# A change to a kernel

A Trainium2 kernel in raw Bass. Each change is traced through the code before it is run; then its result is given, and at the end why.

## The inputs

The reference program's inputs, by name, type and shape:

~~~text
L0_attn_x: float32 [8, 256, 128]
L0_attn_Wq: float32 [128, 128]
L0_attn_bq: float32 [128]
L0_attn_Wk: float32 [128, 128]
L0_attn_bk: float32 [128]
L0_attn_Wv: float32 [128, 128]
L0_attn_bv: float32 [128]
L0_attn_Wo: float32 [128, 128]
L0_attn_bo: float32 [128]
L0_ffn_Wr: float32 [128, 8]
L0_ffn_br: float32 [8]
L0_ffn_W1: float32 [8, 128, 512]
L0_ffn_b1: float32 [8, 512]
L0_ffn_g1: float32 [8, 512]
L0_ffn_be1: float32 [8, 512]
L0_ffn_W2: float32 [8, 512, 128]
L0_ffn_b2: float32 [8, 128]
L0_ffn_g2: float32 [8, 128]
L0_ffn_be2: float32 [8, 128]
L0_c: float32 [8, 128]
L0_wmod: float32 [128, 768]
~~~

## The kernel

This version passes the check below. Parts that the changes do not touch are left out, as marked.

~~~python
import numpy as np
import concourse.bass as bass
from concourse import mybir
from contextlib import ExitStack
F32 = mybir.dt.float32
BF16 = mybir.dt.bfloat16
I32 = mybir.dt.int32
U32 = mybir.dt.uint32
# ... lines 9 to 15 stand in the diff
E, F = 8, 512
TOP = 2
C = S // P
NT = B * C
G = 4
BG = B // G
TG = NT // G
# ... lines 23 to 33 stand in the diff
U = 6
FIRST = U + (NS - 1) % U
ROUNDS = (NS - FIRST) // U
LOOPED = FIRST + ROUNDS * U
NR = NS // U + 1
RW = U + 2
NE = NR * U + U
K_ID, K_TRI, K_INV, K_FWD = 0, P, 2 * P, 2 * P + C * S
K_HM = K_FWD + C * NF
K_IOTA = K_HM + H
K_LT = K_IOTA + E
# ... lines 45 to 52 stand in the diff
B_G1 = B_BV + 1
B_BE1 = B_G1 + E * FC
B_B1 = B_BE1 + E * FC
B_N = B_B1 + E * F // P
def constants():
    c = np.zeros((P, K_N), np.float64)
    c[:, K_ID:K_ID + P] = np.eye(P)
    c[:, K_TRI:K_TRI + P] = np.triu(np.ones((P, P)), 1)
    k, n = np.arange(P)[:, None], np.arange(S)[None, :]
    turn = 2 * np.pi * ((k * n) % S) / S
    sign = 1.0 - 2.0 * (np.arange(S) % 2)
    inv = np.stack([2 * np.cos(turn) / S, 2 * np.sin(turn) / S])
    inv[0, 0] = 1.0 / S
    inv[1, 0] = sign / S
    c[:, K_INV:K_INV + 2 * S] = inv.transpose(1, 0, 2).reshape(P, 2 * S)
    fwd = np.zeros((S, NF))
    fwd[:, :P] = np.cos(turn).T
    fwd[:, P:2 * P] = np.sin(turn).T
    fwd[:, P] = sign
    fwd[:DK, S:] = np.eye(DK)
    c[:, K_FWD:K_FWD + C * NF] = fwd.reshape(C, P, NF).transpose(1, 0, 2).reshape(P, C * NF)
    c[:, K_HM:K_HM + H] = np.arange(P)[:, None] // DK == np.arange(H)[None]
    c[:, K_IOTA:K_IOTA + E] = E - np.arange(E)
    c[:, K_LT:K_LT + E * E] = np.tril(np.ones((E, E)), -1).reshape(-1)
# ... lines 77 to 89 stand in the diff
            return ctx.enter_context(nc.sbuf_tensor(name, shape, dt))
        def sem(name):
            return ctx.enter_context(nc.semaphore(name))
        cst = sb("cst", [P, K_N])
        ident = cst[:, K_ID:K_ID + P]
        inv = cst[:, K_INV:K_INV + 2 * S].rearrange("p (r n) -> p r n", r=2)
        fwd = cst[:, K_FWD:K_FWD + C * NF].rearrange("p (c n) -> p c n", c=C)
        headmask = cst[:, K_HM:K_HM + H]
        iota = cst[:, K_IOTA:K_IOTA + E]
        below = cst[:, K_LT:K_LT + E * E].rearrange("p (a b) -> p a b", a=E)
# ... lines 100 to 106 stand in the diff
        pa = sb("pa", [P, A_N])
        cT, wm = pa[:, A_C:A_C + B], pa[:, A_MOD:A_MOD + 6 * D]
# ... lines 109 to 116 left out
        brb = sb("brb", [P, E])
        w1 = sb("w1", [P, E, F])
        w2 = sb("w2", [P, E * FC, D])
        g2b = sb("g2b", [P, E, D])
        be2b = sb("be2b", [P, E, D])
# ... lines 122 to 127 left out
        b2p = sb("b2p", [3, E * D], BF16)
        ones = sb("ones", [P, P])
# ... lines 130 to 136 stand in the diff
        rowt = sb("rowt", [B, 2, 3, D])
        MB = sb("MB", [P, B, 5, D])
        st = sb("st", [P, NT, 6])
        mv = sb("mv", [P, NT, 2])
        sd = sb("sd", [P, NT])
        rs = sb("rs", [P, NT])
        HF = sb("HF", [P, B, NF])
        QK = sb("QK", [P, B, 2, 2 * D])
        TT = sb("TT", [P, 2, BG, 2, D])
        AD = sb("AD", [P, B, 2, D])
# ... lines 147 to 153 left out
        flag = sb("flag", [1, 1], I32)
        work = sb("work", [P, 1, S])
        top = sb("top", [P, 8])
# ... lines 157 to 163 stand in the diff
        eq = sb("eq", [P, NT, TOP, E])
# ... lines 165 to 191 stand in the diff
        hmv = sb("hmv", [P, U, 4])
        yst = sb("yst", [P, U, 6])
        ymv = sb("ymv", [P, U, 4])
# ... lines 195 to 205 stand in the diff
        mod_mm, mod_rows, mod_T = sem("mod_mm"), sem("mod_rows"), sem("mod_T")
        var1, std1, norm1 = sem("var1"), sem("std1"), sem("norm1")
        hf_mm, hf_cp, hf_ok = sem("hf_mm"), sem("hf_cp"), sem("hf_ok")
        qk_mm, qk_cp, qk_dc = sem("qk_mm"), sem("qk_cp"), sem("qk_dc")
        prod, dcfix = sem("prod"), sem("dcfix")
        corr, maxed, exped, topped = sem("corr"), sem("maxed"), sem("exped"), sem("topped")
# ... lines 212 to 228 stand in the diff
        f_gate, f_sum, f_gb, f_out, s_out = sem("f_gate"), sem("f_sum"), sem("f_gb"), sem("f_out"), sem("s_out")
        class Steps:
            def __init__(self, eng, s):
                self.eng, self.sem, self.n = eng, s, 0
            def mark(self, ins):
                self.n += 1
                ins.then_inc(self.sem, 1)
# ... lines 236 to 241 stand in the diff
            me.then(eng.tensor_copy(parts[:, 1, :], rest[:, 0, :]))
            me.then(eng.tensor_tensor(rest[:, 1, :], rest[:, 0, :], parts[:, 1, :], ALU.subtract))
# ... lines 244 to 267 stand in the diff
            def load_x(g):
                sp.dma_start(X[:, g * TG:(g + 1) * TG, :], x_v[:, g * TG:(g + 1) * TG, :]).then_inc(s_x[g], 16)
            load_x(0)
            sp.dma_start(pa[:, :], packa).then_inc(s_pa, 16)
            sp.dma_start(cst[:, :], const).then_inc(s_cst, 16)
            load_x(1)
            sp.dma_start(bo8[:, :], bo.rearrange("(a n) -> a n", a=1).broadcast_to([B, D])).then_inc(s_bo, 16)
            sp.dma_start(pb[:, :], packb).then_inc(s_pb, 16)
            sp.dma_start(rp[:, :], rowpack).then_inc(s_rp, 16)
# ... lines 277 to 283 stand in the diff
            sp.wait_ge(s_modw, 16)
            for n, (k0, k1_) in enumerate(((0, 2), (2, 5))):
                sp.dma_start(MB[:, :, k0:k1_, :], modrows[:, k0:k1_, :].rearrange("(a b) k d -> a b k d", a=1)
                             .broadcast_to([P, B, k1_ - k0, D])).then_inc(s_modr[n], 16)
            sp.dma_start(w1[:, :, :], W1.rearrange("e d f -> d e f")).then_inc(s_w1, 16)
# ... lines 289 to 324 stand in the diff
                for k in range(TOP):
                    sp.dma_start(Y[:, k, g * TG:(g + 1) * TG, :],
                                 results[k * T + g * TG * P:k * T + (g + 1) * TG * P, :]
# ... lines 328 to 333 left out
        def _(gp):
# ... lines 335 to 339 left out
            gp.wait_ge(s_cst, 16)
            me.mark(gp.tensor_copy(trib[:, :], cst[:, K_TRI:K_TRI + P]))
            gp.wait_ge(s_rp, 16)
# ... lines 343 to 351 stand in the diff
                gp.tensor_tensor(v, v, bqk.rearrange("p (a n) -> p a n", a=1).broadcast_to([1, BG, 2 * D]),
                                 ALU.add).then_inc(qk_dc, 1)
            gp.wait_ge(v_cp, 1)
# ... lines 355 to 357 left out
            gp.wait_ge(s_modr[0], 16)
            for b in range(B):
                if b % BG == 0:
# ... lines 361 to 395 stand in the diff
                    gp.tensor_tensor(Y[:, 0, b * C:(b + 1) * C, :], Y[:, 0, b * C:(b + 1) * C, :],
                                     MB[:, b, 4:5, :].broadcast_to([P, C, D]), ALU.mult).then_inc(f_gb, 1)
        @block.scalar
        def _(ac):
# ... lines 400 to 429 left out
                  accum_out=Z[:, b:b + 1]).then_inc(exped, 1)
            def std_second(g):
# ... lines 432 to 439 stand in the diff
                ac.wait_ge(be_mm, 2)
                for i in range(n * E * FC // 2, (n + 1) * E * FC // 2):
                    last = a(w2[:, i, :], w2[:, i, :], ACT.Copy, scale=g1c[:, i:i + 1])
                last.then_inc(w2_ok, 1)
# ... lines 444 to 452 stand in the diff
                h, w, z = (u - 1) % U, (u - 2) % U, (u - 3) % U
                if late or 2 <= t < NS + 2:
                    ac.wait_ge(l_rT, t - 1)
                    nc.scalar.copy(rT[:, w % V, :, :].rearrange("p c t -> p (c t)"), ps[:, 2 + w % 2, :]).then_inc(l_rTc, 1)
                if late or 1 <= t <= NS:
                    ac.wait_ge(l_hvar, t)
                    a(hmv[:, h, 2:3], hmv[:, h, 1:2], ACT.Sqrt, bias=eps[:, :]).then_inc(l_hstd, 1)
                if late or t < NS:
                    ac.wait_ge(l_h, t + 1)
                    a(r[:, u % V, :], ps[:, u % 2, :], ACT.Relu).then_inc(l_relu, 1)
                if late or t < NS - 1:
                    turn_rows(t + 1, (u + 1) % U)
                if late or 3 <= t < NS + 3:
                    ac.wait_ge(l_yvar, t - 2)
                    a(ymv[:, z, 2:3], ymv[:, z, 1:2], ACT.Sqrt, bias=eps[:, :]).then_inc(l_ystd, 1)
                if late or 2 <= t < NS + 2:
                    ac.wait_ge(l_y, t - 1)
                    a(yr[:, w, :], ps[:, 4 + w % 2, 0:D], ACT.Relu).then_inc(l_yrelu, 1)
            def turn_rows(t, u):
# ... lines 472 to 479 stand in the diff
                a(Y[:, 1, t, :], Y[:, 1, t, :], ACT.Copy, scale=gate[:, 1, t:t + 1]).then_inc(f_gate, 1)
        @block.vector
        def _(ve):
# ... lines 483 to 579 left out
            def second_norm(g):
                t0, t1 = g * TG, (g + 1) * TG
                ve.wait_ge(o_mm, g + 1)
                ve.wait_ge(xga_ok, (g + 1) * BG)
                me.then(v.tensor_tensor(x1[:, t0:t1, :].rearrange("p t d -> p (t d)"),
                                        xga[:, t0:t1, :].rearrange("p t d -> p (t d)"), ps[:, 4 + g, :], ALU.add))
                for t in range(t0, t1):
                    me.mark(v.bn_stats(st[:, t, :], x1[:, t, :]))
                ve.wait_ge(dve, me.n)
                for t in range(t0, t1):
                    last = v.bn_aggr(mv[:, t, :], st[:, t, :])
                last.then_inc(var2, 1)
# ... lines 592 to 635 stand in the diff
            corr_max(0)
            product(3)
# ... lines 638 to 640 left out
            divide(0)
            overflow()
# ... lines 643 to 680 stand in the diff
            v.tensor_tensor(gate[:, 1, :], ed[:, :], gate[:, 0, :], ALU.mult).then_inc(gates_ok, 1)
            ve.wait_ge(be_mm, 2)
            ve.wait_ge(s_rp, 16)
# ... lines 684 to 687 left out
            def step(t, u, turn, expert):
                late = not isinstance(t, int)
# ... lines 690 to 706 left out
                    ve.wait_ge(l_relu, t + 1)
                    v.bn_stats(hst[:, u, :], r[:, u % V, :]).then_inc(l_hst, 1)
# ... lines 709 to 729 stand in the diff
                if b % BG == BG - 1:
                    ins.then_inc(f_out, 1)
            for b in range(B):
                for t in range(b * C, (b + 1) * C):
                    ve.wait_ge(f_gate, t + 1)
                    last = v.scalar_tensor_tensor(Y[:, 0, t, :], Y[:, 0, t, :], gate[:, 0, t:t + 1], Y[:, 1, t, :], ALU.mult, ALU.add)
# ... lines 736 to 740 left out
        def _(pe):
            mm = nc.tensor.matmul
            tr = nc.tensor.transpose
# ... lines 744 to 781 left out
            def be1_w2(n):
                pe.wait_ge(s_w2, 16)
                pe.wait_ge(qk_cp, B)
                for e in range(n * 4, n * 4 + 4):
                    for c in range(FC):
                        ins = mm(ps[0:1, 2 + n, (e % 4) * D:(e % 4 + 1) * D], be1c[:, e * FC + c:e * FC + c + 1],
                                 w2[:, e * FC + c, :], start=c == 0, stop=c == FC - 1)
                ins.then_inc(be_mm, 1)
            def v_wo(h):
                for b in range(h * BH, (h + 1) * BH):
                    ins = mm(ps[:, h, (b % 4) * D:(b % 4 + 1) * D], BD[:, b, :, :].rearrange("p h i -> p (h i)"), wo,
# ... lines 793 to 797 left out
            def attention_out(g):
                for i in range(g * TG, (g + 1) * TG):
                    b, c = i // C, i % C
                    ins = mm(ps[:, 4 + g, (i % TG) * D:(i % TG + 1) * D], srt[:, b, c * P:(c + 1) * P], MM[:, b, :],
                             start=True, stop=True)
                ins.then_inc(o_mm, 1)
# ... lines 804 to 825 stand in the diff
            correlate(3)
# ... lines 827 to 835 left out
            pe.wait_ge(m_ok, B)
# ... lines 837 to 854 stand in the diff
            def turn_rows(t, u, turn):
                pe.wait_ge(s_xg[u], turn * 16 + 16)
                tr(ps[:, 6 + u % 2, 0:P], XG[:, u, 0:D], ident).then_inc(l_xT, 1)
            def step(t, u, turn, expert):
                late = not isinstance(t, int)
# ... lines 860 to 865 left out
                if has_y:
                    pe.wait_ge(l_rn, t - 1)
                    for c in range(FC):
                        ins = tr(ps[:, 2 + w % 2, c * P:(c + 1) * P], r[:, w % V, c * P:(c + 1) * P], ident)
# ... lines 870 to 879 left out
                if has_y:
# ... lines 881 to 888 left out
                    for c in range(FC):
                        ins = mm(o, rT[:, w % V, c, :], w2[:, bass.ds(ey * FC + c, 1), :].rearrange("p a d -> p (a d)"),
# ... lines 891 to 904 stand in the diff
        "packb": np.concatenate([a["Wq"], a["Wk"], a["Wv"], a["Wo"], a["Wr"], a["bv"][:, None], a["g1"].reshape(E * FC, P).T,
# ... lines 906 to 919 stand in the diff
~~~

## The check

Each version is built for the chip and then run in the instruction-level simulator with its race detector on. The run must end, and the outputs must be finite and agree with the reference within bounds. A version can fail by a data race, a semaphore race, a deadlock, NaN or inf, wrong values, a read of memory that it has not written, or a refusal by the build. The simulator fills memory that was never written with NaN and refuses most reads of bytes that still belong to an earlier tile. The race detector takes semaphore waits and drains, with what follows from them, as order. Queue order serves between TensorE's matmuls and transposes, except in the row-tile case below; on another engine it does not order a compute instruction's write after an earlier compute instruction's read, whatever the distance. It also counts as data races, when nothing orders them, two engines on one PSUM bank and 32-partition quadrant, reads included; two matmuls from different row tiles of one tiling mode into one bank and quadrant; and two Pool instructions in which different Q7 cores both read or both write the same 16 partitions, the cores being counted from each operand's start partition. A wait on an engine's compute instruction covers its earlier compute instructions. Most reads of SBUF or PSUM bytes last written under another tensor's name are refused, padding included.

## Change 1, to the kernel above

~~~diff
--- before.py
+++ after.py
@@ -9,7 +9,7 @@
 ALU = mybir.AluOpType
 ACT = mybir.ActivationFunctionType
 AX = mybir.AxisListType.X
-TENSOR, POOL = mybir.EngineType.PE, mybir.EngineType.Pool
+TENSOR, VECTOR = mybir.EngineType.PE, mybir.EngineType.DVE
 P = 128
 B, S, D = 8, 256, 128
 H, DK = 16, 8
@@ -23,11 +23,7 @@
 T = B * S
 FC = F // P
 EPS = 1e-5
-NS_MIN = TOP * T // P
 NS = (TOP * T + E * (P - 1)) // P
-ND = NS - NS_MIN
-RS = T + P
-W = D + 1
 NF = S + DK
 HALF = 2
 BH = B // HALF
@@ -45,8 +41,11 @@
 K_Q = K_LT + E * E
 K_S = K_Q + T // P
 K_M0 = K_S + NE
-K_RS = K_M0 + 1
-K_N = K_RS + E
+K_P1 = K_M0 + 1
+K_ROW = K_P1 + 1
+K_J = K_ROW + P
+K_SP = K_J + NT * TOP
+K_N = K_SP + NS
 A_C, A_MOD, A_N = 0, B, B + 6 * D
 B_QK, B_V, B_O, B_R = 0, 2 * D, 3 * D, 4 * D
 B_BV = B_R + E
@@ -77,13 +76,12 @@
     c[:, K_Q:K_Q + T // P] = P * np.arange(T // P)
     c[:, K_S:K_S + NE] = np.arange(NE)
     c[:, K_M0] = np.arange(P) != 0
-    c[:, K_RS:K_RS + E] = RS * np.arange(E)
-    i = np.arange(TOP * NT)[None, :]
-    dest = i * P + np.arange(P)[:, None]
-    unused = np.zeros(((E + ND) * P, W), np.float32)
-    unused[:, D] = (TOP * T + np.arange((E + ND) * P)).astype(np.int32).view(np.float32)
-    return c.astype(np.float32), dest.astype(np.int32), unused
-def build(nc, x, packa, packb, rowpack, bo, br, W1, W2, g2, be2, const, dest, unused, out, modrows, pairs, results):
+    c[:, K_P1] = 1 + np.arange(P)
+    c[:, K_ROW:K_ROW + P] = np.arange(P)
+    c[:, K_J:K_J + NT * TOP] = P * (np.arange(NT)[:, None] + NT * np.arange(TOP)[None]).reshape(-1)
+    c[:, K_SP:K_SP + NS] = TOP * T + P * np.arange(NS)[None, :] + np.arange(P)[:, None] + 1
+    return c.astype(np.float32)
+def build(nc, x, packa, packb, rowpack, bo, br, W1, W2, g2, be2, const, out, modrows, hrows, results):
     ctx = ExitStack()
     with ctx:
         def sb(name, shape, dt=F32):
@@ -100,7 +98,10 @@
         q128 = cst[:, K_Q:K_Q + T // P]
         siota = cst[:, K_S:K_S + NE]
         not0 = cst[:, K_M0:K_M0 + 1]
-        dst = sb("dst", [P, TOP * NT], I32)
+        plus1 = cst[:, K_P1:K_P1 + 1]
+        row128 = cst[:, K_ROW:K_ROW + P]
+        pairtile = cst[:, K_J:K_J + NT * TOP].rearrange("p (t k) -> p t k", k=TOP)
+        spare = cst[:, K_SP:K_SP + NS]
         X = sb("X", [P, NT, D])
         xn = sb("xn", [P, NT, D])
         xga = sb("xga", [P, NT, D])
@@ -130,7 +131,7 @@
         onesb = sb("onesb", [P, P], BF16)
         trib = sb("trib", [P, P], BF16)
         eps = sb("eps", [P, 1])
-        warm = sb("warm", [P, 1])
+        warm, zero = sb("warm", [P, 1]), sb("zero", [P, 1], U32)
         sg = sb("sg", [P, 4, B])
         modT = sb("modT", [P, 2, B])
         rows = sb("rows", [B, 5, D])
@@ -157,7 +158,7 @@
         VT = sb("VT", [P, B, DK])
         BD = sb("BD", [P, B, H, DK])
         MM = sb("MM", [P, B, D])
-        R = sb("R", [P, TOP, NT, W])
+        H2 = sb("H2", [P, NT, D])
         h2T = X[:, :, :]
         lgb = sb("lgb", [P, NT, E])
         lead = sb("lead", [P, NT, 8])
@@ -165,27 +166,35 @@
         sc2, score, posb = (sb(n, [P, NT, E]) for n in ("sc2", "score", "posb"))
         best = sb("best", [P, NT, 8])
         hot = sb("hot", [P, NT, TOP, E])
-        at = sb("at", [P, NT, TOP, E])
+        at = sb("at", [P, 2, NT, TOP, E])
+        place, first = sb("place", [P, NT, TOP]), sb("first", [P, NT, TOP])
+        placei, rowi = sb("placei", [P, NT, TOP], I32), sb("rowi", [P, NT, TOP], I32)
+        rowf, rest, tile = (sb(n, [P, NT, TOP]) for n in ("rowf", "rest", "tile"))
+        onerow = xn[:, :, :].rearrange("p t d -> p (t d)").bitcast(BF16).rearrange("p (j n) -> p j n", j=NT * TOP)
+        onetile = HF[:, :, :].rearrange("p b n -> p (b n)")[:, 0:NT * TOP * NS // 2].bitcast(BF16).rearrange(
+            "p (j n) -> p j n", j=NT * TOP)
+        pairid = X[:, :, :].rearrange("p t d -> p (t d)").bitcast(BF16)[:, 0:NT * TOP * 2 * NS].rearrange(
+            "p (j c n) -> p j c n", j=NT * TOP, c=2)
+        tw = sb("tw", [P, 4, NS])
+        token = sb("token", [P, NE], U32)
+        into = sb("into", [P, NE], U32)
         dm, ed, e1 = (sb(n, [P, NT]) for n in ("dm", "ed", "e1"))
         gate = sb("gate", [P, TOP, NT])
         Mb = sb("Mb", [P, NT, E], BF16)
         nt = sb("nt", [P, 4, E])
         cmpq = sb("cmpq", [P, E, T // P])
         cmpl = sb("cmpl", [P, E, E])
-        cmps = sb("cmps", [1, 2, NE, E])
-        es = sb("es", [1, 5, NE])
+        cmps = sb("cmps", [1, NE, E])
+        es = sb("es", [1, 2, NE])
         etab = sb("etab", [1, NR, RW], I32)
-        rowtab = sb("rowtab", [1, NE], I32)
-        padf = sb("padf", [1, E])
-        padtab = sb("padtab", [1, E], I32)
-        slots = sb("slots", [P, NT, TOP], U32)
-        XG = sb("XG", [P, U, W])
+        etab3 = sb("etab3", [1, NR, RW], I32)
+        XG = sb("XG", [P, U, D])
         V = 3
         reuse = QK[:, :, :, :].rearrange("p b c n -> p (b c n)")
         r = reuse[:, 0:V * F].rearrange("p (u n) -> p u n", u=V)
         rT = reuse[:, V * F:2 * V * F].rearrange("p (u c n) -> p u c n", u=V, c=FC)
         xT = reuse[:, 2 * V * F:2 * V * F + V * P].rearrange("p (u n) -> p u n", u=V)
-        meta = sb("meta", [P, U, 1])
+        src, meta = sb("src", [P, U], U32), sb("meta", [P, U], U32)
         yr = TT[:, :, :, :, :].rearrange("p r b c d -> p (r b c d)")[:, 0:U * D].rearrange("p (u d) -> p u d", u=U)
         yo = AD[:, :, :, :].rearrange("p b c n -> p (b c n)")[:, 0:U * D].rearrange("p (u d) -> p u d", u=U)
         hst = sb("hst", [P, U, 6])
@@ -195,11 +204,11 @@
         Y = QK[:, :, :, :].rearrange("p b c n -> p (b c n)").rearrange("p (k t d) -> p k t d", k=TOP, t=NT)
         x1 = xga
         ps = ctx.enter_context(nc.psum_tensor("ps", [P, 8, 512], F32))
-        s_cst, s_pa, s_pb, s_rp, s_bo, s_br, s_dst = (sem(n) for n in ("s_cst", "s_pa", "s_pb", "s_rp", "s_bo", "s_br", "s_dst"))
+        s_cst, s_pa, s_pb, s_rp, s_bo, s_br = (sem(n) for n in ("s_cst", "s_pa", "s_pb", "s_rp", "s_bo", "s_br"))
         s_x = [sem(f"s_x{g}") for g in range(G)]
         s_w1, s_w2, s_g2, s_b1r = sem("s_w1"), sem("s_w2"), sem("s_g2"), sem("s_b1r")
         s_modw, s_modr = sem("s_modw"), [sem(f"s_modr{n}") for n in range(2)]
-        s_dummy, s_padded = sem("s_dummy"), sem("s_padded")
+        s_h = sem("s_h")
         dve, act, pool = sem("dve"), sem("act"), sem("pool")
         ready = sem("ready")
         silu_ex, silu = sem("silu_ex"), sem("silu")
@@ -212,17 +221,19 @@
         ovf_in, ovf_mm, sorted_ = sem("ovf_in"), sem("ovf_mm"), sem("sorted_")
         v_mm, v_cp, bd_ok, m_mm, m_ok = sem("v_mm"), sem("v_cp"), sem("bd_ok"), sem("m_mm"), sem("m_ok")
         o_mm, xga_ok, x1_ok = sem("o_mm"), sem("xga_ok"), sem("x1_ok")
-        var2, std2, h2_ok, h2_copied, h2t_mm, h2t_cp = sem("var2"), sem("std2"), sem("h2_ok"), sem("h2_copied"), sem("h2t_mm"), sem("h2t_cp")
+        var2, std2, h2_ok, h2t_mm, h2t_cp = sem("var2"), sem("std2"), sem("h2_ok"), sem("h2t_mm"), sem("h2t_cp")
         lg_mm, lg_in, lg_ex, mask_ok, pos_mm = sem("lg_mm"), sem("lg_in"), sem("lg_ex"), sem("mask_ok"), sem("pos_mm")
-        gates_ok, slots_ok, cnt_mm, pads_ok, etab_ok, sent = sem("gates_ok"), sem("slots_ok"), sem("cnt_mm"), sem("pads_ok"), sem("etab_ok"), sem("sent")
+        gates_ok, rows_ok, tiles_ok, id_ok = sem("gates_ok"), sem("rows_ok"), sem("tiles_ok"), sem("id_ok")
+        onerow_ok, tab_mm, token_ok, into_ok, etab_ok = (sem(n) for n in (
+            "onerow_ok", "tab_mm", "token_ok", "into_ok", "etab_ok"))
         be_mm, b2_ok, w2_ok, b1_split, b2_split = sem("be_mm"), sem("b2_ok"), sem("w2_ok"), sem("b1_split"), sem("b2_split")
         s_b2w, s_b2r = sem("s_b2w"), sem("s_b2r")
         s_xg = [sem(f"s_xg{u}") for u in range(U)]
         l_xT, l_xTc, l_h, l_relu = sem("l_xT"), sem("l_xTc"), sem("l_h"), sem("l_relu")
         l_hst, l_hvar, l_hstd, l_hrs, l_rn = sem("l_hst"), sem("l_hvar"), sem("l_hstd"), sem("l_hrs"), sem("l_rn")
         l_rT, l_rTc, l_y, l_yrelu = sem("l_rT"), sem("l_rTc"), sem("l_y"), sem("l_yrelu")
-        l_yst, l_yvar, l_ystd, l_yrs, l_yn = sem("l_yst"), sem("l_yvar"), sem("l_ystd"), sem("l_yrs"), sem("l_yn")
-        l_meta = sem("l_meta")
+        l_yst, l_yvar, l_ystd, l_yrs = sem("l_yst"), sem("l_yvar"), sem("l_ystd"), sem("l_yrs")
+        l_src = sem("l_src")
         l_yg, l_yb = sem("l_yg"), sem("l_yb")
         s_res = [sem(f"s_res{u}") for u in range(U)]
         s_y = [sem(f"s_y{g}") for g in range(G)]
@@ -236,6 +247,7 @@
             def then(self, ins):
                 self.mark(ins)
                 self.eng.wait_ge(self.sem, self.n)
+        JP = 4
         def split(eng, me, whole, parts, rest):
             me.then(eng.tensor_copy(parts[:, 0, :], whole))
             me.then(eng.tensor_tensor(rest[:, 0, :], whole, parts[:, 0, :], ALU.subtract))
@@ -244,24 +256,25 @@
             return eng.tensor_copy(parts[:, 2, :], rest[:, 1, :])
         x_v = x.rearrange("b (c p) d -> p (b c) d", p=P)
         out_v = out.rearrange("b (c p) d -> p (b c) d", p=P)
-        def tiles(eng, step, lag, kind=None):
-            def row(n, t0):
+        def tiles(eng, step, more, kind=None, back=0):
+            table, origin = (etab3, U - 1) if back else (etab, U)
+            def row(table, n, t0):
                 if kind is None:
                     return lambda i: None
                 vals = nc.values_load_multi_w_load_instructions(
-                    etab[0:1, bass.ds(n, 1), :].rearrange("p a n -> p (a n)"), engines=(kind,), min_val=0, max_val=E - 1,
+                    table[0:1, bass.ds(n, 1), :].rearrange("p a n -> p (a n)"), engines=(kind,), min_val=0, max_val=E - 1,
                     skip_runtime_bounds_check_because="the table's entries are held to 0 ... E - 1 where it is made")[1]
-                return lambda i: (lambda back: vals[i - t0 - back])
-            at = row(0, 0)
-            for n in range(lag, FIRST):
-                step(n - lag, (n - lag) % U, (n - lag) // U, at(n - lag))
+                return lambda i: (lambda n: vals[i - t0 - n])
+            at = row(etab, 0, 0)
+            for n in range(FIRST):
+                step(n, n % U, n // U, at(n))
             with eng.Fori(0, ROUNDS) as j:
-                at = row(j + 1, U)
+                at = row(table, j + origin // U, origin)
                 for n in range(FIRST, FIRST + U):
-                    step(j * U + (n - lag), (n - lag) % U, j + (n - lag) // U, at(n - lag))
-            at = row(LOOPED // U, LOOPED // U * U)
-            for n in range(LOOPED, NS + 2):
-                step(n - lag, (n - lag) % U, (n - lag) // U, at(n - lag))
+                    step(j * U + n, n % U, j + n // U, at(n))
+            at = row(table, ROUNDS + origin // U, ROUNDS * U + origin)
+            for n in range(LOOPED, NS + more):
+                step(n, n % U, n // U, at(n))
         block = ctx.enter_context(nc.Block())
         @block.sync
         def _(sp):
@@ -277,7 +290,6 @@
             load_x(2)
             load_x(3)
             sp.dma_start(brb[:, :], br.rearrange("(a n) -> a n", a=1).broadcast_to([P, E])).then_inc(s_br, 16)
-            sp.dma_start(dst[:, :], dest).then_inc(s_dst, 16)
             sp.dma_start(w2[:, :, :], W2.rearrange("e (c p) d -> p (e c) d", p=P)).then_inc(s_w2, 16)
             sp.wait_ge(mod_rows, 1)
             sp.dma_start(modrows, rows[:, :, :]).then_inc(s_modw, 16)
@@ -289,36 +301,19 @@
             for a, b in ((g2b, g2), (be2b, be2)):
                 row = b.rearrange("(a e) d -> a (e d)", a=1).broadcast_to([P, E * D])
                 sp.dma_start(a[:, :, :].rearrange("p e d -> p (e d)"), row).then_inc(s_g2, 16)
-            sp.dma_start(pairs[E * RS:E * RS + ND * P, :], unused[E * P:(E + ND) * P, :]).then_inc(s_dummy, 16)
             sp.wait_ge(b1_split, 1)
             for k in range(3):
                 sp.dma_start(b1r[k:k + 1, :, :].rearrange("a e (q n) -> a (e q) n", n=E * F // P),
                              b1s[:, k, :]).then_inc(s_b1r, 16)
-            sp.wait_ge(pads_ok, 1)
-            for e in range(E):
-                row = sp.value_load(padtab[0:1, e:e + 1], min_val=e * RS, max_val=e * RS + T)
-                sp.dma_start(pairs[bass.ds(row, P), :], unused[e * P:(e + 1) * P, :]).then_inc(s_padded, 16)
+            for g in range(G):
+                sp.wait_ge(h2_ok, g + 1)
+                sp.dma_start(hrows[g * TG * P:(g + 1) * TG * P, :].rearrange("(t p) d -> p t d", p=P),
+                             H2[:, g * TG:(g + 1) * TG, :]).then_inc(s_h, 16)
             sp.wait_ge(b2_ok, 1)
             sp.dma_start(b2w[:, :], b2r.rearrange("a (q n) -> a q n", n=E * D // P)).then_inc(s_b2w, 16)
-            sp.wait_ge(etab_ok, 1)
-            sp.wait_ge(s_dummy, 16)
-            sp.wait_ge(s_padded, 16 * E)
-            sp.wait_ge(sent, 16 * TOP * NT)
-            def load(t, u):
-                row = sp.value_load(rowtab[0:1, bass.ds(t, 1)], min_val=0, max_val=E * RS + (ND - 1) * P)
-                if not isinstance(t, int) or t >= U:
-                    sp.wait_ge(l_meta, t - (U - 1))
-                sp.dma_start(XG[:, u, :], pairs[bass.ds(row, P), :]).then_inc(s_xg[u], 16)
-            for n in range(U):
-                load(n, n)
             sp.wait_ge(b2_split, 1)
             for k in range(3):
                 sp.dma_start(b2p[k:k + 1, :].rearrange("a (q n) -> a q n", n=E * D // P), b2s[:, k, :]).then_inc(s_b2r, 16)
-            with sp.Fori(1, NS // U) as j:
-                for u in range(U):
-                    load(j * U + u, u)
-            for n in range(NS // U * U, NS):
-                load(n, n % U)
             for u in range(U):
                 sp.wait_ge(s_res[u], 16 * len(range(u, NS, U)))
             for g in range(G):
@@ -343,9 +338,8 @@
             me.then(gp.tensor_scalar(bqk, bqk, float(S), None, ALU.mult))
             gp.wait_ge(s_pb, 16)
             split(gp, me, b1w, b1s, b1t).then_inc(b1_split, 1)
-            gp.wait_ge(s_dst, 16)
-            for k in range(TOP):
-                me.mark(gp.tensor_copy(R[:, k, :, D].bitcast(I32), dst[:, k * NT:(k + 1) * NT]))
+            me.mark(gp.memset(token[:, NS:NE], 0))
+            me.mark(gp.memset(zero[:, :], 0))
             for g in range(G):
                 gp.wait_ge(qk_cp, (g + 1) * BG)
                 v = QK[0:1, g * BG:(g + 1) * BG, 0, :]
@@ -361,35 +355,38 @@
                     gp.wait_ge(s_x[b // BG], 16)
                 gp.tensor_tensor(xga[:, b * C:(b + 1) * C, :], X[:, b * C:(b + 1) * C, :],
                                  MB[:, b, 1:2, :].broadcast_to([P, C, D]), ALU.add).then_inc(xga_ok, 1)
+            def next_rows(t, u):
+                gp.tensor_tensor(src[:, u:u + 1], token[:, bass.ds(t, 1)], zero[:, :], ALU.add).then_inc(l_src, 1)
+            def gather(u):
+                gp.indirect_dma_start(XG[:, u, :], None, hrows, bass.IndirectOffsetOnAxis(src[:, u:u + 1], 0)).then_inc(s_xg[u], 16)
+            def send(u):
+                gp.indirect_dma_start(results, bass.IndirectOffsetOnAxis(meta[:, u:u + 1], 0),
+                                      yo[:, u, :], None).then_inc(s_res[u], 16)
             gp.wait_ge(pool, me.n)
-            for g in range(G):
-                gp.wait_ge(h2_copied, g + 1)
-                gp.wait_ge(slots_ok, g + 1)
-                for i in range(g * TG, (g + 1) * TG):
-                    for k in range(TOP):
-                        gp.indirect_dma_start(pairs, bass.IndirectOffsetOnAxis(slots[:, i, k:k + 1], 0),
-                                              R[:, k, i, :], None).then_inc(sent, 16)
-            gp.wait_ge(etab_ok, 1)
-            gp.wait_ge(s_g2, 32)
-            def send(t, u):
-                gp.indirect_dma_start(results, bass.IndirectOffsetOnAxis(meta[:, u, 0:1].bitcast(U32), 0),
-                                      yo[:, u, :], None).then_inc(s_res[u], 16)
-            def scale(t, u, turn, expert):
-                e = expert(0)
-                gp.wait_ge(l_yn, t + 1)
-                gp.tensor_tensor(yo[:, u, :], yr[:, u, :], g2b[:, bass.ds(e, 1), :].rearrange("p a d -> p (a d)"),
-                                 ALU.mult).then_inc(l_yg, 1)
-                before = not isinstance(t, int) or t >= 1
-                if before:
-                    gp.wait_ge(l_yb, t)
-                gp.wait_ge(l_yg, t + 1)
-                gp.tensor_tensor(yo[:, u, :], yo[:, u, :], be2b[:, bass.ds(e, 1), :].rearrange("p a d -> p (a d)"),
-                                 ALU.add).then_inc(l_yb, 1)
-                if before:
-                    send(t - 1, (u - 1) % U)
-            tiles(gp, scale, 2, POOL)
-            gp.wait_ge(l_yb, NS)
-            send(NS - 1, (NS - 1) % U)
+            gp.wait_ge(token_ok, 1)
+            gp.wait_ge(s_h, 16 * G)
+            for n in range(4):
+                next_rows(n, n)
+            for n in range(3):
+                gp.wait_ge(l_src, n + 1)
+                gather(n)
+            def step(t, u, turn, expert):
+                late = not isinstance(t, int)
+                gathers, sends = late or t < NS - 3, late or t >= 4
+                if late or t >= 3:
+                    if gathers:
+                        gp.wait_ge(l_xT, t - 2)
+                if gathers:
+                    gp.wait_ge(l_src, t + 4)
+                if sends:
+                    gp.wait_ge(l_yb, t - 3)
+                if late or t < NS - 4:
+                    next_rows(t + 4, (u + 4) % U)
+                if gathers:
+                    gather((u + 3) % U)
+                if sends:
+                    send((u - 4) % U)
+            tiles(gp, step, 4)
             for g in range(G):
                 for b in range(g * BG, (g + 1) * BG):
                     gp.wait_ge(f_sum, b + 1)
@@ -432,8 +429,6 @@
                 ac.wait_ge(var2, g + 1)
                 a(sd[:, g * TG:(g + 1) * TG], mv[:, g * TG:(g + 1) * TG, 1], ACT.Sqrt, bias=eps[:, :]).then_inc(std2, 1)
             def turned(g):
-                ac.wait_ge(h2_ok, g + 1)
-                nc.scalar.copy(R[:, 1, g * TG:(g + 1) * TG, 0:D], R[:, 0, g * TG:(g + 1) * TG, 0:D]).then_inc(h2_copied, 1)
                 ac.wait_ge(h2t_mm, g + 1)
                 nc.scalar.copy(h2T[:, g * TG:(g + 1) * TG, :].rearrange("p t d -> p (t d)"), ps[:, g % 2, :]).then_inc(h2t_cp, 1)
             def scale_w2(n):
@@ -444,9 +439,11 @@
             for g in range(G):
                 std_second(g)
                 turned(g)
+            scale_w2(0)
+            ac.wait_ge(tiles_ok, 1)
+            a(pairid[:, :, 0, :], onetile, ACT.Copy, scale=plus1).then_inc(id_ok, 1)
             ac.wait_ge(lg_in, 1)
             a(ed[:, :], dm[:, :], ACT.Exp).then_inc(lg_ex, 1)
-            scale_w2(0)
             scale_w2(1)
             def step(t, u, turn, expert):
                 late = not isinstance(t, int)
@@ -472,8 +469,7 @@
                 ac.wait_ge(l_xT, t + 1)
                 nc.scalar.copy(xT[:, u % V, :], ps[:, 6 + u % 2, 0:P]).then_inc(l_xTc, 1)
             turn_rows(0, 0)
-            tiles(ac, step, 0)
-            step(NS + 2, (NS + 2) % U, (NS + 2) // U, None)
+            tiles(ac, step, 3)
             ac.wait_ge(gates_ok, 1)
             for t in range(NT):
                 ac.wait_ge(s_y[t // TG], 32)
@@ -592,44 +588,42 @@
                 ve.wait_ge(s_modr[1], 16)
                 ve.wait_ge(var2, g + 1)
                 for t in range(t0, t1):
-                    me.mark(v.scalar_tensor_tensor(R[:, 0, t, 0:D], x1[:, t, :], mv[:, t, 0:1], MB[:, t // C, 2, :],
+                    me.mark(v.scalar_tensor_tensor(H2[:, t, :], x1[:, t, :], mv[:, t, 0:1], MB[:, t // C, 2, :],
                                                    ALU.subtract, ALU.mult))
                 ve.wait_ge(std2, g + 1)
                 me.then(v.reciprocal(rs[:, t0:t1], sd[:, t0:t1]))
                 for t in range(t0, t1):
-                    last = v.scalar_tensor_tensor(R[:, 0, t, 0:D], R[:, 0, t, 0:D], rs[:, t:t + 1], MB[:, t // C, 3, :],
+                    last = v.scalar_tensor_tensor(H2[:, t, :], H2[:, t, :], rs[:, t:t + 1], MB[:, t // C, 3, :],
                                                   ALU.mult, ALU.add)
                 last.then_inc(h2_ok, 1)
-            def route(g):
-                sl = slice(g * TG, (g + 1) * TG)
+            def route(g0, g1):
+                n = (g1 - g0) * TG
+                sl = slice(g0 * TG, g1 * TG)
                 def over_t(a):
-                    return a.rearrange("p (a e) -> p a e", a=1).broadcast_to([P, TG, E])
+                    return a.rearrange("p (a e) -> p a e", a=1).broadcast_to([P, n, E])
                 def over_k(a):
-                    return a[:, sl].rearrange("p t (a e) -> p t a e", a=1).broadcast_to([P, TG, TOP, E])
+                    return a[:, sl].rearrange("p t (a e) -> p t a e", a=1).broadcast_to([P, n, TOP, E])
                 def over_e(a):
-                    return a[:, sl, 0:TOP].rearrange("p t (k a) -> p t k a", a=1).broadcast_to([P, TG, TOP, E])
+                    return a[:, sl, 0:TOP].rearrange("p t (k a) -> p t k a", a=1).broadcast_to([P, n, TOP, E])
                 ve.wait_ge(s_br, 16)
-                ve.wait_ge(lg_mm, g + 1)
-                me.then(v.tensor_tensor(lgb[:, sl, :], ps[:, 4 + g, 0:TG * E].rearrange("p (t e) -> p t e", t=TG),
-                                        over_t(brb[:, :]), ALU.add))
-                for t in range(g * TG, (g + 1) * TG):
+                ve.wait_ge(lg_mm, g1)
+                for g in range(g0, g1):
+                    gl = slice(g * TG, (g + 1) * TG)
+                    me.mark(v.tensor_tensor(lgb[:, gl, :], ps[:, 4 + g, 0:TG * E].rearrange("p (t e) -> p t e", t=TG),
+                                            brb[:, :].rearrange("p (a e) -> p a e", a=1).broadcast_to([P, TG, E]), ALU.add))
+                ve.wait_ge(dve, me.n)
+                for t in range(g0 * TG, g1 * TG):
                     me.mark(v.max(lead[:, t, :], lgb[:, t, :]))
                 ve.wait_ge(dve, me.n)
                 me.then(v.tensor_tensor(eq[:, sl, :, :], over_k(lgb), over_e(lead), ALU.is_equal))
                 me.then(v.tensor_tensor(sc2[:, sl, :], eq[:, sl, 1, :], over_t(iota), ALU.mult))
                 me.then(v.scalar_tensor_tensor(score[:, sl, :], eq[:, sl, 0, :], 2.0 * E, sc2[:, sl, :], ALU.mult, ALU.add))
-                for t in range(g * TG, (g + 1) * TG):
+                for t in range(g0 * TG, g1 * TG):
                     me.mark(v.max(best[:, t, :], score[:, t, :]))
                 ve.wait_ge(dve, me.n)
-                v.tensor_tensor(Mb[:, sl, :], score[:, sl, :], best[:, sl, 1:2].broadcast_to([P, TG, E]), ALU.is_ge).then_inc(mask_ok, 1)
+                v.tensor_tensor(Mb[:, sl, :], score[:, sl, :], best[:, sl, 1:2].broadcast_to([P, n, E]), ALU.is_ge).then_inc(mask_ok, 1)
                 me.mark(v.tensor_tensor(dm[:, sl], lead[:, sl, 1], lead[:, sl, 0], ALU.subtract))
                 me.mark(v.tensor_tensor(hot[:, sl, :, :], over_k(score), over_e(best), ALU.is_equal))
-                ve.wait_ge(pos_mm, g + 1)
-                me.then(v.tensor_tensor(posb[:, sl, :], ps[:, 4 + g, P:P + TG * E].rearrange("p (t e) -> p t e", t=TG),
-                                        over_t(cst[:, K_RS:K_RS + E]), ALU.add))
-                me.then(v.tensor_tensor(at[:, sl, :, :], hot[:, sl, :, :], over_k(posb), ALU.mult))
-                with nc.allow_low_precision("one term of each sum is not zero, and it is below 2 ** 24"):
-                    v.tensor_reduce(slots[:, sl, :], at[:, sl, :, :], AX, ALU.add).then_inc(slots_ok, 1)
             product(0)
             product(1)
             product(2)
@@ -643,38 +637,62 @@
             divide(1)
             sort_rest()
             second_norm(0)
-            route(0)
             second_norm(1)
-            for g in range(1, G):
-                if g + 1 < G:
-                    second_norm(g + 1)
-                route(g)
+            second_norm(2)
+            route(0, 2)
+            second_norm(3)
+            route(2, 3)
+            route(3, 4)
+            ve.wait_ge(dve, me.n)
             v.memset(work[:, 0, 0:1], 0.0).then_inc(lg_in, 1)
-            ve.wait_ge(cnt_mm, 1)
-            cntp = ps[:, 6, 256:256 + E]
-            me.mark(v.tensor_tensor(padf[:, :], ps[0:1, 6, 256:256 + E], cst[0:1, K_RS:K_RS + E], ALU.add))
-            me.then(v.tensor_tensor(cmpq[:, :, :], cntp.rearrange("p (e a) -> p e a", a=1).broadcast_to([P, E, T // P]),
+            def with_hot(a, b):
+                return v.tensor_tensor(at[:, a], hot[:, :, :, :], b, ALU.mult)
+            ve.wait_ge(pos_mm, 1)
+            me.mark(v.tensor_tensor(cmpq[:, :, :], ps[:, 0, 256:256 + E].rearrange("p (e a) -> p e a", a=1).broadcast_to([P, E, T // P]),
                                     q128.rearrange("p (a q) -> p a q", a=1).broadcast_to([P, E, T // P]), ALU.is_gt))
+            me.then(with_hot(0, ps[:, 0, 0:NT * E].rearrange("p (t a e) -> p t a e", a=1, e=E).broadcast_to([P, NT, TOP, E])))
             me.mark(v.tensor_reduce(nt[:, 0, :], cmpq[:, :, :], AX, ALU.add))
-            v.tensor_copy(padtab[:, :], padf[:, :]).then_inc(pads_ok, 1)
-            ve.wait_ge(dve, me.n)
-            me.then(v.tensor_tensor(cmpl[:, :, :], below, nt[:, 0:1, :].broadcast_to([P, E, E]), ALU.mult))
-            me.then(v.tensor_reduce(nt[:, 1, :], cmpl[:, :, :], AX, ALU.add))
+            me.then(v.tensor_reduce(place[:, :, :], at[:, 0], AX, ALU.add))
+            me.mark(v.tensor_tensor(cmpl[:, :, :], below, nt[:, 0:1, :].broadcast_to([P, E, E]), ALU.mult))
+            me.then(v.tensor_copy(placei[:, :, :], place[:, :, :]))
+            me.mark(v.tensor_reduce(nt[:, 1, :], cmpl[:, :, :], AX, ALU.add))
+            me.then(v.tensor_scalar(rowi[:, :, :], placei[:, :, :], P - 1, None, ALU.bitwise_and))
+            v.tensor_copy(rowf[:, :, :], rowi[:, :, :]).then_inc(rows_ok, 1)
+            me.then(with_hot(1, nt[:, 1, :].rearrange("p (a b e) -> p a b e", a=1, b=1).broadcast_to([P, NT, TOP, E])))
+            ve.wait_ge(rows_ok, 1)
+            me.mark(v.tensor_tensor(rest[:, :, :], place[:, :, :], rowf[:, :, :], ALU.subtract))
+            me.then(v.tensor_reduce(first[:, :, :], at[:, 1], AX, ALU.add))
+            me.then(v.scalar_tensor_tensor(tile[:, :, :], rest[:, :, :], 1.0 / P, first[:, :, :], ALU.mult, ALU.add))
+            v.tensor_tensor(onetile, tile[:, :, :].rearrange("p t (k a) -> p (t k) a", a=1).broadcast_to([P, NT * TOP, NS]),
+                            siota[:, 0:NS].rearrange("p (a s) -> p a s", a=1).broadcast_to([P, NT * TOP, NS]),
+                            ALU.is_equal).then_inc(tiles_ok, 1)
+            ve.wait_ge(tiles_ok, 1)
+            v.tensor_tensor(pairid[:, :, 1, :], onetile,
+                            pairtile.rearrange("p t (k a) -> p (t k) a", a=1).broadcast_to([P, NT * TOP, NS]),
+                            ALU.mult).then_inc(id_ok, 1)
+            for j in range(0, NT * TOP, JP):
+                v.tensor_tensor(onerow[:, j:j + JP, :], row128.rearrange("p (a r) -> p a r", a=1).broadcast_to([P, JP, P]),
+                                rowf[:, :, :].rearrange("p t (k a) -> p (t k) a", a=1)[:, j:j + JP].broadcast_to([P, JP, P]),
+                                ALU.is_equal).then_inc(onerow_ok, 1)
             me.then(v.tensor_tensor(nt[:, 2, :], nt[:, 1, :], nt[:, 0, :], ALU.add))
-            me.then(v.tensor_tensor(cmps[:, 0, :, :], siota[0:1, :].rearrange("p (s a) -> p s a", a=1).broadcast_to([1, NE, E]),
+            me.then(v.tensor_tensor(cmps[:, :, :], siota[0:1, :].rearrange("p (s a) -> p s a", a=1).broadcast_to([1, NE, E]),
                                     nt[0:1, 2:3, :].broadcast_to([1, NE, E]), ALU.is_ge))
-            me.mark(v.tensor_tensor(cmps[:, 1, :, :], cmps[:, 0, :, :], nt[0:1, 0:1, :].broadcast_to([1, NE, E]), ALU.mult))
-            me.then(v.tensor_reduce(es[:, 0, :], cmps[:, 0, :, :], AX, ALU.add))
-            me.mark(v.tensor_reduce(es[:, 1, :], cmps[:, 1, :, :], AX, ALU.add))
-            me.then(v.tensor_scalar(es[:, 2, :], es[:, 0, :], float(E - 1), None, ALU.min))
-            for n0, width in ((0, U), (U, RW - U)):
-                me.mark(v.tensor_copy(etab[:, :, n0:n0 + width],
-                                      es[:, 2, n0:n0 + NR * U].rearrange("p (n u) -> p n u", u=U)[:, :, 0:width]))
-            me.then(v.tensor_tensor(es[:, 3, :], siota[0:1, :], es[:, 1, :], ALU.subtract))
-            me.then(v.tensor_scalar(es[:, 4, :], es[:, 0, :], float(RS // P), None, ALU.mult))
-            me.then(v.tensor_tensor(es[:, 2, :], es[:, 3, :], es[:, 4, :], ALU.add))
-            me.then(v.tensor_scalar(es[:, 1, :], es[:, 2, :], float(P), None, ALU.mult))
-            v.tensor_copy(rowtab[:, :], es[:, 1, :]).then_inc(etab_ok, 1)
+            me.then(v.tensor_reduce(es[:, 0, :], cmps[:, :, :], AX, ALU.add))
+            me.then(v.tensor_scalar(es[:, 1, :], es[:, 0, :], float(E - 1), None, ALU.min))
+            for table, n0 in ((etab, 0), (etab3, U - 1)):
+                rows_ = (NE - n0) // U - 1
+                for i, width in ((0, U), (U, RW - U)):
+                    last = v.tensor_copy(table[:, 0:rows_, i:i + width],
+                                         es[:, 1, n0 + i:n0 + i + rows_ * U].rearrange("p (n u) -> p n u", u=U)[:, :, 0:width])
+            last.then_inc(etab_ok, 1)
+            ve.wait_ge(tab_mm, 1)
+            me.then(v.tensor_reduce(tw[:, 1, :], ps[:, 1, 0:2 * NS].rearrange("p (c s) -> p s c", c=2), AX, ALU.add))
+            me.mark(v.tensor_scalar(tw[:, 2, :], tw[:, 1, :], float(T), float(-T), ALU.is_gt, ALU.mult))
+            me.then(v.scalar_tensor_tensor(tw[:, 3, :], tw[:, 1, :], 0.0, spare, ALU.is_equal, ALU.mult))
+            me.then(v.scalar_tensor_tensor(tw[:, 0, :], tw[:, 1, :], -1.0, tw[:, 2, :], ALU.add, ALU.add))
+            v.tensor_scalar(token[:, 0:NS], tw[:, 0, :], 0.0, None, ALU.max).then_inc(token_ok, 1)
+            v.scalar_tensor_tensor(into[:, 0:NS], tw[:, 1, :], -1.0, tw[:, 3, :], ALU.add, ALU.add).then_inc(into_ok, 1)
+            ve.wait_ge(into_ok, 1)
             ve.wait_ge(lg_ex, 1)
             me.then(v.tensor_scalar(e1[:, :], ed[:, :], 1.0, None, ALU.add))
             me.then(v.reciprocal(gate[:, 0, :], e1[:, :]))
@@ -709,21 +727,24 @@
                 if has_z:
                     ve.wait_ge(l_ystd, t - 2)
                     v.reciprocal(ymv[:, z, 3:4], ymv[:, z, 2:3]).then_inc(l_yrs, 1)
+                    e = expert(3)
+                    v.scalar_tensor_tensor(yr[:, z, :], yr[:, z, :], ymv[:, z, 0:1], g2b[:, bass.ds(e, 1), :].rearrange("p a d -> p (a d)"),
+                                           ALU.subtract, ALU.mult).then_inc(l_yg, 1)
                 if has_h:
                     if late or t >= U:
                         ve.wait_ge(s_res[u], turn * 16)
                     ve.wait_ge(l_hst, t + 1)
-                    v.tensor_copy(meta[:, u, :].bitcast(I32), XG[:, u, D:W].bitcast(I32)).then_inc(l_meta, 1)
+                    v.tensor_copy(meta[:, u:u + 1], into[:, bass.ds(t, 1)])
                     v.bn_aggr(hmv[:, u, 0:2], hst[:, u, :]).then_inc(l_hvar, 1)
                 if has_z:
-                    ve.wait_ge(l_yrs, t - 2)
-                    v.tensor_scalar(yr[:, z, :], yr[:, z, :], ymv[:, z, 0:1], ymv[:, z, 3:4],
-                                    ALU.subtract, ALU.mult).then_inc(l_yn, 1)
+                    ve.wait_ge(l_yg, t - 2)
+                    v.scalar_tensor_tensor(yo[:, z, :], yr[:, z, :], ymv[:, z, 3:4], be2b[:, bass.ds(e, 1), :].rearrange("p a d -> p (a d)"),
+                                           ALU.mult, ALU.add).then_inc(l_yb, 1)
                 if late or 2 <= t < NS + 2:
                     ve.wait_ge(l_yrelu, t - 1)
                     v.bn_stats(yst[:, y, :], yr[:, y, :]).then_inc(l_yst, 1)
-            tiles(ve, step, 0)
-            step(NS + 2, (NS + 2) % U, (NS + 2) // U, None)
+            ve.wait_ge(s_g2, 32)
+            tiles(ve, step, 3, VECTOR, back=3)
             def final(b):
                 ve.wait_ge(f_gb, b + 1)
                 ins = v.tensor_tensor(xn[:, b * C:(b + 1) * C, :], Y[:, 0, b * C:(b + 1) * C, :], x1[:, b * C:(b + 1) * C, :], ALU.add)
@@ -804,22 +825,31 @@
             def logits(g):
                 pe.wait_ge(h2_ok, g + 1)
                 for i in range(g * TG, (g + 1) * TG):
-                    ins = tr(ps[:, g % 2, (i % TG) * D:(i % TG + 1) * D], R[:, 0, i, 0:D], ident)
+                    ins = tr(ps[:, g % 2, (i % TG) * D:(i % TG + 1) * D], H2[:, i, :], ident)
                 ins.then_inc(h2t_mm, 1)
                 pe.wait_ge(h2t_cp, g + 1)
                 for i in range(g * TG, (g + 1) * TG):
                     ins = mm(ps[:, 4 + g, (i % TG) * E:(i % TG + 1) * E], h2T[:, i, :], wr, start=True, stop=True)
                 ins.then_inc(lg_mm, 1)
-            def places(g):
-                pe.wait_ge(mask_ok, g + 1)
-                o, t0 = ps[:, 4 + g, P:P + TG * E], g * TG
-                ins = mm(o, trib[:, :], Mb[:, t0:t0 + TG, :].rearrange("p t e -> p (t e)"), start=True, stop=False,
-                         skip_group_check=True)
-                for j in range(t0 + TG - 1):
-                    first = max(j + 1 - t0, 0)
-                    ins = mm(o[:, first * E:TG * E], onesb[:, :], Mb[:, j:j + 1, :].broadcast_to([P, TG - first, E]),
-                             start=False, stop=j == t0 + TG - 2, skip_group_check=True)
+            def places():
+                pe.wait_ge(mask_ok, 3)
+                o = ps[:, 0, 0:NT * E]
+                mm(o, trib[:, :], Mb[:, :, :].rearrange("p t e -> p (t e)"), start=True, stop=False, skip_group_check=True)
+                for j in range(NT - 1):
+                    mm(o[:, (j + 1) * E:NT * E], onesb[:, :], Mb[:, j:j + 1, :].broadcast_to([P, NT - 1 - j, E]),
+                       start=False, stop=j == NT - 2, skip_group_check=True)
+                for j in range(NT):
+                    ins = mm(ps[:, 0, 256:256 + E], onesb[:, :], Mb[:, j, :], start=False, stop=j == NT - 1,
+                             skip_group_check=True)
                 ins.then_inc(pos_mm, 1)
+            def slot_table():
+                pe.wait_ge(id_ok, 2)
+                for j in range(NT * TOP):
+                    if j % JP == 0:
+                        pe.wait_ge(onerow_ok, j // JP + 1)
+                    ins = mm(ps[:, 1, 0:2 * NS], onerow[:, j, :], pairid[:, j, :, :].rearrange("p c n -> p (c n)"),
+                             start=j == 0, stop=j == NT * TOP - 1)
+                ins.then_inc(tab_mm, 1)
             correlate(0)
             correlate(1)
             correlate(2)
@@ -837,18 +867,13 @@
             for g in range(G):
                 attention_out(g)
             logits(0)
-            places(0)
             be1_w2(0)
             logits(1)
-            for g in range(1, G):
-                if g + 1 < G:
-                    logits(g + 1)
-                places(g)
-                if g == 1:
-                    be1_w2(1)
-            for i in range(NT):
-                ins = mm(ps[:, 6, 256:256 + E], onesb[:, :], Mb[:, i, :], start=i == 0, stop=i == NT - 1)
-            ins.then_inc(cnt_mm, 1)
+            be1_w2(1)
+            logits(2)
+            logits(3)
+            places()
+            slot_table()
             pe.wait_ge(etab_ok, 1)
             pe.wait_ge(s_w1, 16)
             pe.wait_ge(s_b1r, 48)
@@ -891,14 +916,14 @@
                                  start=False, stop=c == FC - 1)
                     ins.then_inc(l_y, 1)
             turn_rows(0, 0, 0)
-            tiles(pe, step, 0, TENSOR)
+            tiles(pe, step, 2, TENSOR)
 def kernel(**inputs):
     from concourse import bacc
     from concourse.bass_utils import run_bass_kernel_spmd
     nc = bacc.Bacc("TRN2", target_bir_lowering=False, num_devices=1)
     a = {n.removeprefix("L0_").removeprefix("attn_").removeprefix("ffn_"):
          np.asarray(v) for n, v in inputs.items()}
-    table, dest, unused = constants()
+    table = constants()
     arrays = {
         "x": a["x"],
         "packa": np.concatenate([a["c"].T, a["wmod"]], 1),
@@ -906,14 +931,14 @@
                                  a["be1"].reshape(E * FC, P).T, a["b1"].reshape(P, E * F // P)], 1),
         "rowpack": np.concatenate([a["b2"].reshape(-1), a["bq"], a["bk"]])[None],
         "bo": a["bo"], "br": a["br"], "W1": a["W1"], "W2": a["W2"], "g2": a["g2"], "be2": a["be2"],
-        "const": table, "dest": dest, "unused": unused,
+        "const": table,
     }
     arrays = {n: np.ascontiguousarray(v) for n, v in arrays.items()}
     args = [nc.dram_tensor(n, v.shape, mybir.dt.from_np(v.dtype), kind="ExternalInput").ap() for n, v in arrays.items()]
     out = nc.dram_tensor("out", [B, S, D], F32, kind="ExternalOutput").ap()
     modrows = nc.dram_tensor("modrows", [B, 5, D], F32).ap()
-    pairs = nc.dram_tensor("pairs", [E * RS + ND * P, W], F32).ap()
-    results = nc.dram_tensor("results", [TOP * T + (E + ND) * P, D], F32).ap()
-    build(nc, *args, out, modrows, pairs, results)
+    hrows = nc.dram_tensor("hrows", [T, D], F32).ap()
+    results = nc.dram_tensor("results", [TOP * T + NS * P, D], F32).ap()
+    build(nc, *args, out, modrows, hrows, results)
     r = run_bass_kernel_spmd(nc, [arrays], core_ids=[0])
     return r.results[0]["out"]
~~~

### Trace

1. Hunks in order.
- Constants: `K_RS` goes; `K_P1`, `K_ROW`, `K_J`, `K_SP` come; `dest` and `unused` go.
- Buffers: `R` becomes `H2`. `at` doubles. `onerow` lies on `xn`, `onetile` on `HF`, `pairid` on `X`. New: `tw`, `token`, `into`, `etab3`, `src`, `zero`; `meta` is U32.
- Semaphores: `s_h`, `rows_ok`, `tiles_ok`, `id_ok`, `onerow_ok`, `tab_mm`, `token_ok`, `into_ok`, `l_src` come; `slots_ok`, `sent`, `l_meta`, `l_yn` and others go.
- `tiles` gains `more` and `back`.
- SP: writes `hrows` and stops loading tiles.
- Pool: gathers `XG` and sends `yo`, with no scaling.
- ACT: writes half of `pairid`; `scale_w2(0)` moves.
- DVE: `route` is batched; the slot table and the g2/be2 work come here.
- PE: `places` in bank 0, `slot_table` in bank 1.

2. Numbers. NS = 5112 // 128 = 39, FIRST = 8, ROUNDS = 5, LOOPED = 38, NR = 7, RW = 8, NE = 48. Do the tables cover the indices? For `etab3`, n0 = 5 and `rows_` = 43 // 6 - 1 = 6; its last source slice is 11..46. DVE in the loop reads row j with origin 5 and index n - 5 - 3 = 0..5, so n = 8, j = 0 gives tile 5. The tail reads row 5, origin 35, n = 38..41, indices 0..3. The prologue's n = 3..7 uses `etab` entries 0..4. For PE, row j + 1, origin 6, n = 8..13 uses 2..7, or 0..5 two tiles back; its tail row is 6, which `etab` has. All are in range.

3. Slot mathematics. `place` is the rank inside an expert; `bitwise_and` with 127 gives the row, (place - row)/128 + first gives the tile. `first` is the exclusive prefix of `nt[:, 0, :]` through `below`. The matmul contracts over tokens in a tile: out[row, tile] = (1 + p) + 128(t + 16k), that is pair + 1. Is bf16 enough? 1 + p is at most 128, and 128·31 needs five significant bits: exact. For pair ≥ 2048, tw1 > T and T is subtracted. An empty slot has tw1 = 0, `token` is clamped to 0 and `into` is 4096 + 128n + p, below `TOP * T + NS * P`. The values agree.

4. PSUM in `places`. The first matmul has `start=True` on bank 0, the rest `start=False`. Do the count columns at 256 inherit old sums? The Trainium skill's PSUM page says the first flag clears the bits of the whole 2 KiB bank, so the first count write overwrites and later ones add. Bank 0's previous content, `logits(2)`'s transpose, was copied by ACT before `h2t_cp` reached 3, which PE waited for. Bank 1 is free likewise at `h2t_cp` 4.

5. Can PE overwrite bank 1 in the loop while DVE reduces it into `tw`? Loop matmuls need a gathered tile, gathers wait `token_ok`, and that follows the `me.then` of the reduce. Bank 0's reads precede DVE's `id_ok`, for which PE waits. Both are ordered.

6. Aliases. `onerow`: 32·128 bf16 = 8192 bytes, exactly `xn`. `pairid`: 4992 of X's 8192 bytes, over `h2T`. ACT writes it after `tiles_ok`, hence after `pos_mm`, hence after PE's last `h2T` read. `onetile` takes 624 of 2112 words in `HF`. All carry the same tensor's name. Older readers of `xn` and `HF` stand partly in omitted lines; the printed attention chain precedes these writes.

7. Routing order. `mask_ok` gets three increments from `route(0, 2)`, `route(2, 3)`, `route(3, 4)`; PE waits 3. `route(0, 2)` waits `lg_mm` 2, and PE reaches that with `logits(0)`, `be1_w2(0)`, `logits(1)`, needing from DVE only `h2_ok` 2. ACT's `scale_w2(0)` waits `be_mm` 2, which PE reaches before `logits(2)`. `id_ok` gets one from ACT and one from DVE, and PE waits for both. `lg_ex` is awaited only after `into_ok`. There is no cycle.

8. DVE chain. `rowf` is marked by `rows_ok`, waited before `rest`. `first` follows the `me.then` of `with_hot(1, ...)`. `tw` slots 2 and 3 are both covered before tw0. `etab` loads by DVE come after `wait_ge(into_ok, 1)`, a later DVE instruction than both tables. The integer `bitwise_and` immediate is raw bits per the Trainium skill's DVE operand page; the printed lines pass an integer, `P - 1`.

9. Pool loop, `XG`. Step t gathers tile t + 3 into the slot of t - 3 after `l_xT` ≥ t - 2, so that tile's transpose is done. Late steps t = 36, 37 gather tiles 39 and 40; their `token` columns are zeroed by `gp.memset(token[:, NS:NE], 0)`, and slots 3 and 4 held tiles 33 and 34, transposed by then. Nobody reads those extras.

10. Pool loop, `src`. `next_rows(t + 4)` overwrites the slot of tile t - 2. Is that gather finished? For t ≥ 4, `l_yb` ≥ t - 3 comes from DVE step t - 1, which already waited `l_relu` ≥ t, so tile t - 1 and, through PE's in-order waits, t - 2 have arrived. At t = 2 there is neither an `l_xT` nor an `l_yb` wait: tile 6 writes `src[:, 0]` behind gather 0. What remains is `l_src` ≥ 6, raised by `next_rows(5)`, a Pool instruction after gather 0. The Trainium skill's DMA page has the Q7 cores compute the descriptors, so the offsets are read in the Pool instruction, which that wait covers. At t = 3 gather 1 is covered the same way. This closes only if the offset read counts as Pool's and not as the transfer's.

11. Send side. `send` of tile t - 4 waits `l_yb` ≥ t - 3; the unmarked `meta` copy precedes it on DVE. `meta` and `yo` are rewritten after `s_res[u]` ≥ turn·16. The send of tile t - 6 is at Pool step t - 2, needing DVE step t - 3, so DVE step t does not starve. The tail runs to t = 42, sending tile 38.

12. DVE tile work. The first product writes `yr` after `l_ystd`, which implies the earlier `bn_stats` read ended. The second waits `l_yg`, covering the reciprocal too. ACT's next write of that `yr` slot, six tiles on, has waited a later `l_hvar`. `s_g2` 32 is waited before the loop. Operands all start at partition 0 in SBUF.

13. SP: four `hrows` writes, `s_h` awaited at 64 in full. The `b2` path waits on DVE work that does not depend on SP's later loads. Space falls, since `R` of 16,512 bytes is replaced by `H2` of 8,192 and small tables.

14. Weighing: no certain fault was found. The riskiest new access is the rewrite of `src[:, 0]` at Pool step 2, closed by `gp.wait_ge(l_src, t + 4)`; a data race there is the likeliest alternative. The forecast is a pass.

Verdict before the run: it passes the check (chance of passing: 72 in 100).

### Result

The version failed with a data race.

~~~text
RaceCondition: Single-core race (core 0)
WRITE(src) without proper synchronization with prior op READ(src) that updates s_xg0 to 16, but this WRITE only waited on s_xg0 >= 0.
Prior Instruction I-168 :  PL DMACopy out=[dt.float32@XG_set:[[768, 128], [1, 128]]] in=[dt.float32@hrows_set:[[128, 2048], [1, 128]], dt.uint32@src_set:[[6, 128], [1, 1]], R[Pool_last_index_166]] queue=qPoolDynamic mode=Copy oob_is_err=True cce_op=AluOpType.bypass single_packet=False ant_dge_precooked=False  update:S[s_xg0]+=16
Current Instruction I-188 :  PL TensorTensor wait:S[l_src]>=6 out=[dt.uint32@src_set:[[6, 128], [1, 1]]] in=[dt.uint32@token_set+6:[[48, 128], [1, 1]], dt.uint32@zero_set:[[1, 128], [1, 1]]] op=AluOpType.add  update:S[l_src]++1
~~~

## Trying a fix

Step 10 describes this access but clears it: I-188 is `next_rows(6)` rewriting `src[:, 0]`, I-168 is `gather(0)`, whose offset read ends only with `s_xg0` at 16. `l_src` >= 6 counts Pool instructions, not that transfer. Waiting `l_xT` >= t - 1 covers tile t - 2, steps 2 and 3.

~~~diff
--- before.py
+++ after.py
@@ -374,7 +374,7 @@
                 late = not isinstance(t, int)
                 gathers, sends = late or t < NS - 3, late or t >= 4
-                if late or t >= 3:
+                if late or t >= 2:
                     if gathers:
-                        gp.wait_ge(l_xT, t - 2)
+                        gp.wait_ge(l_xT, t - 1)
                 if gathers:
                     gp.wait_ge(l_src, t + 4)
~~~

The transpose that raises `l_xT` to t - 1 waited for the gather of tile t - 2, so every rewrite of `src` follows the full count of the transfer that read it. That includes tile 7 at step 3. No cycle arises: Pool has issued gathers through tile t + 2 by then, and PE turns tile t - 2 in its step t - 3. The largest count, 36, is reached. What remains is a fault later in the loop, or after it, that the first one hid. Chance of passing: 82 in 100.

The patched version passed the check.

The run confirms that the wait on `l_xT` removes the reported race; the patched version was not run on a chip. It cures the fault at steps 2 and 3, though no run tested step 3 alone. It also makes `gather(5)` wait for tile 0's transpose. From step 4 `l_yb` already covered the slot. That PE turns tile t - 2 "in its step t - 3" rests on left-out lines and is only likely.

## Why change 1 failed

The rule is that an indirect DMA's read of its offsets belongs to the transfer and ends with its completion semaphore; the race message applies it. Before the change no offset buffer fed these loads: SP took `row` by `sp.value_load` and sent plain DMAs. Harm on a chip is unclear: Q7 cores generate the descriptors, and each takes its instructions in strict FIFO order.

The trace in hindsight. Step 10 reached the exact pair and even wrote that its argument closes only if the offset read counts as Pool's, yet the forecast treated the place as closed. Its conclusion that the offsets "are read in the Pool instruction, which that wait covers" is false under the check.

The printed gather ends in `.then_inc(s_xg[u], 16)`, and the full completion count is the ordering an author has. The code already shows the pattern for the other offset buffer: `meta` is rewritten only after `ve.wait_ge(s_res[u], turn * 16)`. The patched version gives `src` an equivalent order through PE's transpose.

"At t = 3 gather 1 is covered the same way" is false for the same reason. The argument for t >= 4 holds, through `l_yb` and `l_relu`. Step 14 repeats the false closing line, though it rightly ranks this place as the riskiest.

To carry over. When a small ring of offsets feeds indirect DMAs, check at every step, the warm-up steps included, that the rewrite of a slot is ordered after something that follows from that DMA's own completion semaphore. A wait on a later compute instruction of the issuing engine alone does not give that order.
